# A change to a kernel

A Trainium2 kernel in raw Bass. Each change is traced through the code before it is run; then its result is given, and at the end why.

## The inputs

From the reference program:

~~~python
kernel_name = 'mk_perceiver_d1_seqx_r4_670a15'
~~~

The reference program's inputs, by name, type and shape:

~~~text
x: float32 [4, 256, 256]
ctx_1024: float32 [4, 4096, 256]
L0_xattn_w1_w: float32 [256, 256]
L0_xattn_w1_b: float32 [256]
L0_xattn_w2_w: float32 [256, 512]
L0_xattn_w2_b: float32 [256]
L0_attn_q_w: float32 [256, 256]
L0_attn_q_b: float32 [256]
L0_attn_k_w: float32 [256, 256]
L0_attn_k_b: float32 [256]
L0_attn_v_w: float32 [256, 256]
L0_attn_v_b: float32 [256]
L0_attn_o_w: float32 [256, 256]
L0_attn_o_b: float32 [256]
L0_ffn_gate_w: float32 [8, 256]
L0_ffn_wg: float32 [8, 1024, 256]
L0_ffn_wu: float32 [8, 1024, 256]
L0_ffn_wd: float32 [8, 256, 1024]
~~~

## The kernel

This version passes the check below. Parts that the changes do not touch are left out, as marked.

~~~python
import concourse.bass as bass
from concourse import mybir
from contextlib import ExitStack
F32 = mybir.dt.float32
F32R = mybir.dt.float32r
I32 = mybir.dt.int32
BF16 = mybir.dt.bfloat16
ALU = mybir.AluOpType
ACT = mybir.ActivationFunctionType
X_AXIS = mybir.AxisListType.X
P = 128
BATCH, NTOK, D = 4, 256, 256
KEYS = 4096
TOK = BATCH * NTOK
TILES = TOK // P
TPB = NTOK // P
DUOS = TILES // 2
DC = D // P
KT = KEYS // P
BANK = 512
TPG = BANK // P
CHUNKS = KEYS // BANK
PIECES = KEYS // BANK
PAIR = 2
PAIRS = KT // PAIR
HEADS, DH, WIN = 16, 16, 64
# ... lines 27 to 30 left out
QUAD = 32
QUADS = P // QUAD
# ... lines 33 to 37 left out
E, INNER, TOPK = 8, 1024, 2
IC = INNER // P
MAT = D * INNER // P
NMAT = 3
MATGROUPS = MAT // BANK
SLOT_TILES = (TOK * TOPK + E * (P - 1)) // P
SLOTS = SLOT_TILES * P
SPARE = P // 2
PICKS = TOPK * TILES
RESULTS = TOK * TOPK
WARM = 8
KEPT = STRIPS * HEADS * QUAD
FILLS = ["queries", "keys", "values", "shifted values"]
LAST_NORM, LAST_TURN = 3, 6
LAST_ROWS = [(0, 2), (2, 4), (4, 6), (6, 7), (7, 8)]
# ... lines 53 to 58 stand in the diff
LATE = 7
EARLY = [1, 3]
AHEAD = 4
EPS = 1e-5
# ... lines 63 to 65 left out
EPB = E // BATCH
PPB = EPB * NMAT
STEPS = MAT // BANK
KPI = 2
IPK = IC // KPI
def perceiver(nc, x, ctx, w1_w, w1_b, w2_w, w2_b, q_w, q_b, k_w, k_b, v_w, v_b, o_w, o_b,
              gate_w, wg, wu, wd, out):
    stack = ExitStack()
    with stack:
        def sb(name, cols, dt=F32):
            return stack.enter_context(nc.sbuf_tensor(name, [P, cols], dt))
        def sem(name):
            return stack.enter_context(nc.semaphore(name))
        up_dram = nc.dram_tensor("turned_up", [E, D, 2 * INNER], F32).ap()
        down_dram = nc.dram_tensor("turned_down", [E, P, MAT], F32).ap()
# ... lines 81 to 105 left out
        _, pT_f, _, headsT_f = cut(region_s, [TILES * D, 4 * BANK, DC * TOK, DC * TOK])
# ... lines 107 to 109 left out
        w_up = [region_a[:, n * 2 * MAT:(n + 1) * 2 * MAT] for n in range(2)]
        w_down = [region_a[:, (4 + n) * MAT:(5 + n) * MAT] for n in range(2)]
        x3n_f, place_row_f, x3nT_f, _ = cut(region_s, [TILES * D, PICKS * P, DC * TOK, DC * TOK])
# ... lines 113 to 115 left out
        hid = [x3nT_f[:, n * INNER:(n + 1) * INNER] for n in range(2)]
        *xg, hidT0, hidT1, yt0, yt1, silu0, silu1 = cut(region_w, [D] * AHEAD + [INNER] * 2 + [D] * 2 + [INNER] * 2)
        hidT, yt, silu = [hidT0, hidT1], [yt0, yt1], [silu0, silu1]
# ... lines 119 to 125 left out
            return [stack.enter_context(nc.sbuf_tensor(f"{name}_{part}", [P, cols], F32R)) for part in ("high", "low")]
# ... lines 127 to 132 left out
        w_hi, w_lo = [t[:, :].rearrange("p (r c n) -> p r c n", r=3, c=DC) for t in wide_parts]
# ... lines 134 to 141 left out
        zeros = sb("zeros", D + 1)[:, :]
        row_numbers, spare_row, way_base = sb("row_numbers", P), sb("spare_row", 1), sb("way_base", PICKS)
        priority, tile_start = sb("priority", E), sb("tile_start", SLOT_TILES)
# ... lines 145 to 183 left out
        prob, prob_rest = sb("prob", PICKS), sb("prob_rest", PICKS)
# ... lines 185 to 187 left out
        prob_parts = sb("prob_parts", PARTS * PICKS, BF16)[:, :].rearrange("p (v i) -> p v i", v=PARTS)
# ... lines 189 to 195 left out
        first = sb("first_tile", E)
        tileno = sb("tile_numbers", SLOT_TILES)
        owner = sb("owner", SLOT_TILES, I32)
        begun = sb("begun", SLOT_TILES * (E - 1))[:, :].rearrange("p (j e) -> p j e", j=SLOT_TILES)
        psum = stack.enter_context(nc.psum_tensor("psum", [P, 8 * BANK], F32))
        bank = [psum[:, n * BANK:(n + 1) * BANK] for n in range(8)]
# ... lines 202 to 207 left out
        ctx_loaded = [[sem(f"ctx_loaded{n}_{q}") for q in range(4)] for n in range(2)]
# ... lines 209 to 236 left out
        x3_ready, bias3_ready = [sem(f"x3_ready{s}") for s in range(len(LAST_ROWS))], sem("bias3_ready")
        probs_placed, weights_found = sem("probs_placed"), sem("weights_found")
        rows_stored, places_ready, inverse_done = sem("rows_stored"), sem("places_ready"), sem("inverse_done")
        tokens_ready, owner_ready = sem("tokens_ready"), sem("owner_ready")
        up_loaded = [sem(f"up_loaded{n}") for n in range(2)]
# ... lines 242 to 244 left out
        high_ready, low_ready = sem("high_ready"), sem("low_ready")
        g_done, u_done = sem("g_done"), sem("u_done")
        silu_ready, hid_ready = sem("silu_ready"), sem("hid_ready")
# ... lines 248 to 256 left out
        def seen_scores():
            return psum[:, 0:QUADS * BANK].rearrange("p (j n) -> p j n", j=QUADS)[:, :, 0:SIDES * P].rearrange(
                "p j (a k) -> p j a k", a=SIDES)
        def values_of(b, a, strips):
# ... lines 261 to 266 stand in the diff
            return cols.rearrange("p (h a) -> p h a", a=1).broadcast_to([P, HPC, P])
        small = [(w1_nat.rearrange("p (c n) -> p c n", c=DC), w1_w.rearrange("(c p) n -> p c n", p=P)),
                 (w2_nat.rearrange("p (c n) -> p c n", c=DC), w2_w.rearrange("(c p) n -> p c n", p=P)),
                 (q_nat.rearrange("p (c n) -> p c n", c=DC), q_w.rearrange("(c p) n -> p c n", p=P)),
# ... lines 271 to 273 left out
        biases = [(obr[:, :], o_b.rearrange("(a n) -> a n", a=1).broadcast_to([P, D]))]
        for c in range(DC):
            biases.append((gwT[:, c, :], gate_w[:, c * P:(c + 1) * P].rearrange("e p -> p e")))
        biases += [(cols[:, :], b.rearrange("(c p) -> p c", p=P)) for cols, b in ((qbc, q_b), (kbc, k_b), (vbc, v_b))]
# ... lines 278 to 280 left out
        def _(sp):
# ... lines 282 to 284 left out
            small.insert(3, (b2r[:, :], w2_b.rearrange("(a n) -> a n", a=1).broadcast_to([P, D])))
            with nc.allow_non_contiguous_dma(reason="a small column, once"):
                for (dst, src), loaded in zip(small, [w1_loaded, b1_loaded, w2_loaded, b2_loaded] + [small_loaded] * (len(small) - 4)):
                    sp.dma_start(dst, src).then_inc(loaded, 16)
            def load_ctx(b, n, quarters):
                src = ctx[b].rearrange("(p t) d -> p t d", p=P)
                for q in quarters:
                    t = slice(q * KT // 4, (q + 1) * KT // 4)
# ... lines 293 to 304 left out
            def store_piece(b, k):
# ... lines 306 to 308 left out
                for a in range(QUADS):
                    rows = w_turn[k % 2][a * QUAD:(a + 1) * QUAD, :]
                    if m < 2:
                        dst = up_dram[e, :, m * INNER:(m + 1) * INNER].rearrange("(b r) (a n) -> a r b n", r=QUAD, a=QUADS)[a]
                        src = rows.rearrange("r (b n) -> r b n", b=DC * QUADS)
# ... lines 314 to 319 left out
            sp.dma_start(x3_dram[TOK:TOK + SPARE, :], zeros[0:SPARE, 0:D]).then_inc(zero_stored, 16)
# ... lines 321 to 335 left out
            for n in range(2):
                sp.wait_ge(w_stored[n], 16 * QUADS * E * NMAT // 2 + FIRST)
# ... lines 338 to 341 left out
            def load_up(j):
                n = j % 2
                rows = expert_of(up_dram, j)
                if j >= 2:
                    sp.wait_ge(low_ready, (j - 1) * 4)
                sp.dma_start(w_up[n].rearrange("p (c n) -> p c n", c=DC), rows.rearrange("a (c p) n -> p (a c) n", p=P)).then_inc(up_loaded[n], 16)
            def load_down(j):
                n = j % 2
                rows = expert_of(down_dram, j)
                if j >= 2:
                    sp.wait_ge(y_done, j - 1)
                sp.dma_start(w_down[n], rows.rearrange("a p n -> p (a n)")).then_inc(down_loaded[n], 16)
# ... lines 354 to 362 left out
            sp.wait_ge(owner_ready, 1)
# ... lines 364 to 368 left out
            for n in range(2):
                sp.wait_ge(y_stored[n], 16 * ((SLOT_TILES + 1 - n) // 2))
# ... lines 371 to 378 left out
        def _(pool):
            for room in rooms:
                pool.sem_inc(room, FIRST)
            nc.gpsimd.memset(zeros, 0.0).then_inc(consts, 1)
# ... lines 383 to 408 left out
            nc.gpsimd.affine_select(out=lower_i, in_=lower_i, compare_op=ALU.is_gt, fill=0.0, base=0,
                                    pattern=[[1, E], [-1, E]], channel_multiplier=0).then_inc(consts, 1)
# ... lines 411 to 431 left out
            for t in range(TPB):
                nc.gpsimd.tensor_copy(mask_b[t][:, :].rearrange("p (a k) -> p a k", a=SIDES),
                                      mask[t][:, :].rearrange("p (a k) -> p a k", a=1).broadcast_to([P, SIDES, P])).then_inc(masks_ready, 1)
# ... lines 435 to 437 left out
            def root(b):
                two = slice(2 * b, 2 * b + 2)
                pool.wait_ge(var_ready, DUOS + b + 1)
                nc.gpsimd.tensor_tensor(sd[:, two], mv[:, two, 1], eps_c[:, :].broadcast_to([P, 2]), ALU.add).then_inc(sd_ready, 1)
                pool.wait_ge(sd_ready, DUOS + b + 1)
                nc.gpsimd.tensor_tensor(rstd[:, two], sd[:, two], minus_half[:, :].broadcast_to([P, 2]), ALU.pow).then_inc(rstd_ready, 1)
            def rows_normed(b):
                root(b)
                pool.wait_ge(rstd_ready, b + 1)
                for t in range(TPB):
                    at = b * TPB + t
                    nc.gpsimd.tensor_scalar(x2n[:, t, :], xr[:, at, :], mv[:, at, 0:1], rstd[:, at:at + 1],
                                            ALU.subtract, ALU.mult).then_inc(xn_ready, 1)
# ... lines 451 to 454 left out
                nc.gpsimd.tensor_tensor(part, part, obr[:, :].rearrange("p (a d) -> p a d", a=1).broadcast_to([P, TPB, D]),
                                        ALU.add).then_inc(biased, 1)
            pool.wait_ge(setup_act, 11)
            queries_high_part(0)
            for b in range(BATCH):
# ... lines 460 to 465 left out
                for g in range(PAIRS):
# ... lines 467 to 479 left out
                    nc.gpsimd.tensor_tensor(val_lo[:, g % 4], ctx_sb[n][:, g * PAIR:(g + 1) * PAIR, :], val_hi[:, g % 4].bitcast(F32),
                                            ALU.subtract).then_inc(val_ready, 1)
# ... lines 482 to 485 left out
            for n, (b, u) in enumerate(WORK):
                pool.wait_ge(inv_ready, n + 1)
                nc.gpsimd.tensor_tensor(local[u], local[u], over_keys(hinv[:, u, :]), ALU.mult).then_inc(normed, 1)
                if n == LAST_NORM:
                    rows_normed(BATCH - 1)
            for s in range(2):
                pool.wait_ge(rstd3_ready, s + 1)
                for t in range(*LAST_ROWS[s]):
                    nc.gpsimd.tensor_scalar(x3n[:, t, :], xr[:, t, :], mv[:, t, 0:1], rstd[:, t:t + 1],
                                            ALU.subtract, ALU.mult).then_inc(x3_ready[s], 1)
            def gather_rows(j):
# ... lines 497 to 499 left out
                pool.indirect_dma_start(
                    out=xg[n], out_offset=None,
                    in_=x3_dram, in_offset=bass.IndirectOffsetOnAxis(ap=token[:, j:j + 1], axis=0)).then_inc(xg_loaded[n], 16)
            def store_results(j):
# ... lines 504 to 508 left out
                nc.gpsimd.tensor_tensor(pool_pause[:, 0:1], zeros[:, 0:1], zeros[:, 0:1], ALU.add).then_inc(paused, 1)
# ... lines 510 to 522 left out
        def _(act):
# ... lines 524 to 527 left out
            def turned_norm(k, dst, banks, done, at, out):
                deviation(k, 0)
                for s in range(DUOS):
# ... lines 531 to 533 left out
                    copy(dst[:, :, 2 * s * P:(2 * s + 2) * P], bank[banks[s]].rearrange("p (c n) -> p c n", c=DC)).then_inc(out, 1)
            def copy(dst, src):
                return nc.scalar.activation(dst, src, ACT.Copy)
# ... lines 537 to 539 left out
            for s, dst in enumerate((w1T, w2T[:, 0:DC, :], w2T[:, DC:2 * DC, :])):
                act.wait_ge(setup_done, DUOS + s + 1)
                copy(dst, bank[s].rearrange("p (c n) -> p c n", c=DC)).then_inc(setup_act, 1)
# ... lines 543 to 545 left out
            for s in range(4):
                act.wait_ge(setup_done, 8 + s)
                kc, half = s // 2, s % 2
                nc.scalar.activation(bfT[:, kc, half * BANK:(half + 1) * BANK], bank[(2, 7, 0, 1)[s]], ACT.Identity,
                                     bias=b1c[:, kc:kc + 1], scale=float(D) ** -0.5).then_inc(setup_act, 1)
            for s, dst in enumerate((qwT, kwT, vwT, owT)):
                act.wait_ge(setup_done, 16 + s)
                copy(dst, bank[(2, 7, 3, 4)[s]].rearrange("p (c n) -> p c n", c=DC)).then_inc(setup_act, 1)
            nc.scalar.activation(act_pause[:, 1:2], zeros[:, 0:1], ACT.Exp)
            def rows_turned(b):
                act.wait_ge(x2_turned, b + 1)
                copy(x2nT[:, :, b * NTOK:(b + 1) * NTOK], bank[7].rearrange("p (c n) -> p c n", c=DC)).then_inc(x2T_ready, 1)
            for i in range(BATCH // 2):
                for n in range(2):
                    b = i * 2 + n
                    def ctx_out(ch):
                        for c in range(DC):
# ... lines 563 to 567 left out
                            copy(ctxT_hi[:, ch % 2, c, :], bank[4 * (ch % 2) + c]).then_inc(ctxT_high, 1)
# ... lines 569 to 574 left out
                    def values_high(g):
# ... lines 576 to 579 left out
                        copy(val_hi[:, g % 4], ctx_sb[n][:, g * PAIR:(g + 1) * PAIR, :]).then_inc(val_high_act, 1)
# ... lines 581 to 588 left out
                    for g in range(PAIRS):
                        act.wait_ge(probs_turned, b * PAIRS + g + 1 + FIRST)
                        act.wait_ge(pv_done, b * PAIRS + max(g - 1, 0) + FIRST)
                        copy(pT_hi[:, g % 2], probs_bank(g).rearrange("p (k n) -> p k n", k=PAIR)).then_inc(probsT_high, 1)
# ... lines 593 to 599 left out
            def project_out(b, f):
                act.wait_ge(proj_done, b * len(FILLS) + f + 1)
                cols = slice(b * NTOK, (b + 1) * NTOK)
                for c in range(DC):
                    part = bank[7][:, c * NTOK:(c + 1) * NTOK]
                    if f == 0:
                        last = nc.scalar.activation(qT[:, c, cols], part, ACT.Identity, bias=qbc[:, c:c + 1])
                    elif f == 1:
                        for a in range(SIDES):
                            last = nc.scalar.activation(k_side[:, a, c, cols], part, ACT.Identity, bias=kb_side[a][:, c:c + 1],
                                                        scale=side[:, a:a + 1])
                    else:
                        act.wait_ge(zeroed, 2)
                        strips, width = ((slice(0, STRIPS, 2), BANK), (slice(1, 2), D))[f - 2]
                        last = copy(values_of(b, c, strips), values_from(bank[7][:, 0:width], c))
# ... lines 615 to 619 left out
            def local_evict(n):
                b, u = WORK[n]
                for g in range(GROUPS):
                    at = GROUP0[n] + g
                    act.wait_ge(local_turned, at + 1)
                    copy(pT[:, at % 4], bank[4 + at % 2].rearrange("p (k n) -> p k n", k=TPG)).then_inc(localT_ready, 1)
# ... lines 626 to 631 left out
            def root3(s):
                part = slice(*LAST_ROWS[s])
                act.wait_ge(var_ready, 2 * DUOS + s + 1)
                nc.scalar.activation(sd[:, part], mv[:, part, 1], ACT.Sqrt, bias=eps_c[:, :]).then_inc(sd3_ready, 1)
            def rows_turned3(s):
# ... lines 637 to 642 stand in the diff
            project_out(1, 1)
            local_softmax(2)
            for n in range(len(WORK)):
                local_evict(n)
                if n == len(WORK) - 2:
                    root3(0)
# ... lines 649 to 654 stand in the diff
                    nc.scalar.activation(act_pause[:, 2:3], zeros[:, 0:1], ACT.Sqrt)
                if n == LAST_TURN:
                    rows_turned(BATCH - 1)
                if n in FILL_AT:
                    project_out(*FILL_AT[n])
            root3(2)
            rows_turned3(0)
            root3(3)
# ... lines 663 to 703 stand in the diff
        @block.vector
        def _(dve):
            step = [0]
            def then(ins):
                step[0] += 1
                ins.then_inc(dve_step, 1)
                dve.wait_ge(dve_step, step[0])
            def statistics(two):
                for t in two:
                    last = nc.vector.bn_stats(bn[:, t, :], xr[:, t, :])
                then(last)
# ... lines 715 to 717 left out
            def normalise(k, s, dst):
                two = slice(2 * s, 2 * s + 2)
                dve.wait_ge(sd_ready, k * DUOS + s + 1)
                then(nc.vector.reciprocal(rstd[:, two], sd[:, two]))
                for t in range(2 * s, 2 * s + 2):
                    nc.vector.tensor_scalar(dst[:, t, :], xr[:, t, :], mv[:, t, 0:1], rstd[:, t:t + 1],
                                            ALU.subtract, ALU.mult).then_inc(xn_ready, 1)
# ... lines 725 to 732 left out
            for s in range(4):
                dve.wait_ge(setup_done, 12 + s)
                part = xr[:, 2 * s:2 * s + 2, :]
                then(nc.vector.tensor_tensor(part, part, bank[3 + s].rearrange("p (t d) -> p t d", t=2), ALU.add))
                if s == 0:
                    dve.wait_ge(b2_loaded, 16)
                nc.vector.tensor_tensor(part, part, b2r[:, :].rearrange("p (a d) -> p a d", a=1).broadcast_to([P, 2, D]),
                                        ALU.add).then_inc(setup_dve, 1)
            def key_sides():
                dve.wait_ge(biases_loaded, 16 * len(biases))
                then(nc.vector.tensor_reduce(side[:, :], head_rows[:, :].rearrange("p (j a) -> p a j", a=SIDES), axis=X_AXIS, op=ALU.add))
                for a in range(SIDES):
                    for c in range(DC):
                        nc.vector.tensor_tensor(kb_side[a][:, c:c + 1], kbc[:, c:c + 1], side[:, a:a + 1], ALU.mult).then_inc(sides_ready, 1)
                dve.wait_ge(sides_ready, SIDES * DC)
            def first_queries():
                dve.wait_ge(proj_done, 1)
                for c in range(DC):
                    last = nc.vector.tensor_scalar(qT[:, c, 0:NTOK], bank[2][:, c * NTOK:(c + 1) * NTOK], qbc[:, c:c + 1], None, ALU.add)
# ... lines 752 to 766 left out
            def local_max(n):
                b, u = WORK[n]
                dve.wait_ge(local_done, n + 1)
                nc.vector.tensor_reduce(hmax[:, u, :], seen_scores(), axis=X_AXIS, op=ALU.max).then_inc(row_max, 1)
# ... lines 771 to 773 left out
                nc.vector.tensor_tensor(by_quad(local[u]), seen_scores(), by_quad(over_keys(hmax[:, u, :])),
                                        ALU.subtract).then_inc(less_max, 1)
            def local_sum(n):
                b, u = WORK[n]
                dve.wait_ge(local_exp, n + 1)
                nc.vector.tensor_reduce(hsum[:, u, :], local[u], axis=X_AXIS, op=ALU.add).then_inc(row_sum, 1)
                dve.wait_ge(row_sum, n + 1)
                nc.vector.reciprocal(hinv[:, u, :], hsum[:, u, :]).then_inc(inv_ready, 1)
            for i in range(BATCH // 2):
                for n in range(2):
                    b = i * 2 + n
                    def ctx_low(b, ch):
                        for c in range(DC):
                            dve.wait_ge(ctxT_high, b * (CHUNKS * DC) + (ch * DC + c + 1))
                            nc.vector.tensor_tensor(ctxT_lo[:, ch % 2, c, :], bank[4 * (ch % 2) + c], ctxT_hi[:, ch % 2, c, :].bitcast(F32),
                                                    ALU.subtract).then_inc(ctxT_ready, 1)
                    def queries_low(i):
                        for m in range(2):
                            dve.wait_ge(queries_high, i * 2 + m + 1)
                            nc.vector.tensor_tensor(bf_lo[:, m], bfT[:, :, (2 * i + m) * NTOK:(2 * i + m + 1) * NTOK],
                                                    bf_hi[:, m].bitcast(F32), ALU.subtract).then_inc(queries_ready, 1)
# ... lines 795 to 798 left out
                    def turn_weights(s):
# ... lines 800 to 804 left out
                        if k % NMAT < 2:
                            rows = w_nat[k % 2].rearrange("p (q b r) -> p b q r", b=STEPS * 2, r=QUAD)[:, 2 * part:2 * part + 2]
                            turned = w_turn[k % 2].rearrange("p (b q r) -> p b q r", b=STEPS * 2, r=QUAD)[:, 2 * part:2 * part + 2]
                        else:
                            rows = w_nat[k % 2].rearrange("p (c q j r) -> p q j c r", c=DC, q=STEPS, r=QUAD)[:, part]
                            turned = w_turn[k % 2].rearrange("p (q j c r) -> p q j c r", c=DC, q=STEPS, r=QUAD)[:, part]
                        nc.vector.transpose(turned, rows).then_inc(w_turned, 1)
                    for ch in range(CHUNKS):
                        if ch + 1 < CHUNKS:
                            ctx_low(b, ch + 1)
                        for t in range(TPB):
# ... lines 816 to 818 left out
                            if ch == CHUNKS - 1:
                                dve.wait_ge(scores_out, b * (CHUNKS * TPB) + ch * TPB + t + 1 + FIRST)
                                nc.vector.tensor_reduce(nmax[:, t:t + 1], cmax[:, t, :], axis=X_AXIS, op=ALU.max, negate=True).then_inc(max_ready, 1)
# ... lines 822 to 825 left out
                    def probs_low(g):
                        dve.wait_ge(probsT_high, b * PAIRS + g + 1)
                        nc.vector.tensor_tensor(pT_lo[:, g % 2], probs_bank(g).rearrange("p (k n) -> p k n", k=PAIR), pT_hi[:, g % 2].bitcast(F32),
                                                ALU.subtract).then_inc(probsT_ready, 1)
# ... lines 830 to 847 left out
                    then(nc.vector.tensor_reduce(lsum[:, :], lpart, axis=X_AXIS, op=ALU.add))
                    then(nc.vector.reciprocal(linv[:, :], lsum[:, :]))
# ... lines 850 to 858 left out
                    for t in range(TPB):
                        part = xr[:, b * TPB + t, :]
                        last = nc.vector.scalar_tensor_tensor(out=part, in0=bank[6][:, t * D:(t + 1) * D], scalar=linv[:, t:t + 1], in1=part,
                                                              op0=ALU.mult, op1=ALU.add)
# ... lines 863 to 866 left out
            def output(s):
                t0, t1 = LAST_ROWS[s]
# ... lines 869 to 871 left out
                nc.vector.tensor_tensor(part, part, bank[ROWS_BANK[s]][:, 0:(t1 - t0) * D].rearrange("p (t d) -> p t d", t=t1 - t0),
                                        ALU.add).then_inc(heads_added, 1)
                dve.wait_ge(heads_added, s + 1)
                statistics(range(t0, t1))
            def inverse_root(s):
                part = slice(*LAST_ROWS[s])
                dve.wait_ge(sd3_ready, s + 1)
                nc.vector.reciprocal(rstd[:, part], sd[:, part]).then_inc(rstd3_ready, 1)
            def normalise_rows(s):
                inverse_root(s)
                dve.wait_ge(rstd3_ready, s + 1)
                for t in range(*LAST_ROWS[s]):
                    nc.vector.tensor_scalar(x3n[:, t, :], xr[:, t, :], mv[:, t, 0:1], rstd[:, t:t + 1],
                                            ALU.subtract, ALU.mult).then_inc(x3_ready[s], 1)
# ... lines 886 to 888 left out
            for n in range(len(WORK)):
                if n + 1 < len(WORK):
                    local_sum(n + 1)
                if n + LOOK < len(WORK):
# ... lines 893 to 904 stand in the diff
            nc.vector.scalar_tensor_tensor(out=shift[:, part], in0=mv[:, part, 0], scalar=-1.0, in1=rstd[:, part],
                                           op0=ALU.mult, op1=ALU.mult).then_inc(bias3_ready, 1)
# ... lines 907 to 912 stand in the diff
                return col[:, :].rearrange("p (t a) -> p t a", a=1).broadcast_to([P, TILES, E])
            ranked = priority[:, :].rearrange("p (a e) -> p a e", a=1).broadcast_to([P, TILES, E])
            for n in range(TOPK):
                left = (seen, less_top)[n]
                then(nc.vector.tensor_reduce(top[n][:, :], left, axis=X_AXIS, op=ALU.max))
                then(nc.vector.tensor_tensor(level, left, over_e(top[n]), ALU.is_equal))
                then(nc.vector.tensor_tensor(level, level, ranked, ALU.mult))
                then(nc.vector.tensor_reduce(winner[n][:, :], level, axis=X_AXIS, op=ALU.max))
                nc.vector.tensor_tensor(nth[:, n, 0:TILES, :], ranked, over_e(winner[n]), ALU.is_equal).then_inc(picks_ready, 1)
                dve.wait_ge(picks_ready, n + 1)
# ... lines 923 to 932 stand in the diff
                                         steps[:, :].rearrange("p (a k) -> p a k", a=1).broadcast_to([P, E, E]), ALU.is_gt))
# ... lines 934 to 939 stand in the diff
                last = nc.vector.tensor_tensor(picked[:, n], level, nth[:, n, 0:TILES, :], ALU.mult)
            then(last)
            with nc.allow_low_precision(reason="one whole number below 4096 and zeros"):
                then(nc.vector.tensor_reduce(slot[:, :], picked.rearrange("p n t e -> p (n t) e"), axis=X_AXIS, op=ALU.add))
            nc.vector.tensor_scalar(row_i[:, :], slot[:, :], P - 1, None, ALU.bitwise_and)
            then(nc.vector.tensor_scalar(tile_i[:, :], slot[:, :], P.bit_length() - 1, None, ALU.logical_shift_right))
            def per_pick(cols, n):
                return cols.rearrange("p (i a) -> p i a", a=1).broadcast_to([P, cols.shape[1], n])
            nc.vector.tensor_tensor(ways[:, :, 0], way_base[:, :], row_i[:, :], ALU.subtract)
            then(nc.vector.tensor_tensor(is_tile, tileno[:, :].rearrange("p (a j) -> p a j", a=1).broadcast_to([P, PICKS, SLOT_TILES]),
                                         per_pick(tile_i[:, :], SLOT_TILES), ALU.is_equal))
            for v in range(2):
                nc.vector.tensor_tensor(place_tile[:, :, v, :], is_tile, ways[:, :, v:v + 1].broadcast_to([P, PICKS, SLOT_TILES]), ALU.mult)
            for n in range(TOPK):
# ... lines 954 to 993 stand in the diff
                    dve.wait_ge(tokens_ready, 2)
                if j > 1:
                    dve.wait_ge(y_stored[n], 16 * (j // 2))
                nc.vector.tensor_scalar(yt[n], bank[6][:, 0:D], weight[:, j:j + 1], None, ALU.mult).then_inc(y_ready, 1)
            tile_xgT(0, 0)
            dve.wait_ge(weights_found, 1)
            nc.vector.tensor_reduce(weight[:, :], bank[6][:, 0:PARTS * SLOT_TILES].rearrange("p (v j) -> p j v", v=PARTS),
# ... lines 1001 to 1012 stand in the diff
            for t in range(TILES):
                dve.wait_ge(y_loaded[t], 16)
                then(nc.vector.tensor_tensor(x3n[:, t, :], y_of[:, t, 0, :], y_of[:, t, 1, :], ALU.add))
                nc.vector.tensor_tensor(x3n[:, t, :], x3n[:, t, :], xr[:, t, :], ALU.add).then_inc(out_ready, 1)
        @block.tensor
        def _(pe):
# ... lines 1019 to 1027 left out
            for _ in range(WARM):
                nc.tensor.matmul(bank[7][:, 0:D], zeros[:, 0:P], zeros[:, 0:D], start=True, stop=True)
# ... lines 1030 to 1042 left out
            for s in range(4):
                kc, half = s // 2, s % 2
                for c in range(DC):
                    last = nc.tensor.matmul(bank[(2, 7, 0, 1)[s]], w1T[:, c, kc * P:(kc + 1) * P], xnT[:, c, half * BANK:(half + 1) * BANK],
# ... lines 1047 to 1068 left out
            def project(b, f, out):
                cols = slice(b * NTOK, (b + 1) * NTOK)
                for h in range(2):
                    for c in range(DC):
                        if f == 3:
                            if h == 1:
                                continue
                            rows, w = x2nT[:, c, b * NTOK + WIN:b * NTOK + WIN + P], vwT[:, c, :]
                        elif f < 2:
                            rows, w = (qwT, kwT)[f][:, c, h * P:(h + 1) * P], x2nT[:, c, cols]
                        else:
                            rows, w = x2nT[:, c, b * NTOK + h * P:b * NTOK + (h + 1) * P], vwT[:, c, :]
                        last = nc.tensor.matmul(out[:, h * NTOK:(h + 1) * NTOK], rows, w, start=c == 0, stop=c == DC - 1)
                last.then_inc(proj_done, 1)
            def local_score(n):
# ... lines 1084 to 1089 left out
                first = b * NTOK + t * P
# ... lines 1091 to 1225 left out
            def output_rows(s):
# ... lines 1227 to 1231 left out
                t0, t1 = LAST_ROWS[s]
# ... lines 1233 to 1237 left out
            def rows_turn3(s):
                t0, t1 = LAST_ROWS[s]
# ... lines 1240 to 1265 left out
            def logits(s):
                pe.wait_ge(p3_act, s + 1)
                for t in range(*LAST_ROWS[s]):
                    for c in range(DC):
                        last = nc.tensor.matmul(bank[4][:, t * E:(t + 1) * E], x3nT[:, c, t * P:(t + 1) * P], gwT[:, c, :],
                                                start=c == 0, stop=c == DC - 1)
                return last
            rows_turn3(0)
            output_rows(4)
# ... lines 1275 to 1283 stand in the diff
                pe.wait_ge(picks_ready, n + 1)
                ranks = bank[5][:, 0:BLOCKS * E].rearrange("p (t e) -> p t e", t=BLOCKS)
                nc.tensor.matmul(ranks, earlier[:, :], nth[:, n], start=n == 0, stop=False)
                for t in range(TILES):
                    last = nc.tensor.matmul(ranks[:, t + 1:], ones[:, :], nth[:, n, t:t + 1, :].broadcast_to([P, TILES - t, E]),
                                            start=False, stop=n == TOPK - 1 and t == TILES - 1)
            last.then_inc(ranks_done, 1)
            for n in range(TOPK):
                pe.wait_ge(places_ready, n + 1)
                for i in range(n * TILES, (n + 1) * TILES):
# ... lines 1294 to 1299 stand in the diff
                                        start=i == 0, stop=i == PICKS - 1)
            last.then_inc(weights_found, 1)
            def tile_turn(j):
                n = j % AHEAD
# ... lines 1304 to 1309 left out
            def turn_hid(j, n):
                pe.wait_ge(hid_ready, j + 1)
                if j > 0:
                    pe.wait_ge(hidT_ready, j * 2)
                for half in range(2):
                    for k in range(TPG):
                        at = (half * TPG + k) * P
                        last = turn(bank[4 + half][:, k * P:(k + 1) * P], hid[n][:, at:at + P])
                    last.then_inc(hid_turned, 1)
            def tile_up(j, n):
                for g in range(2 * DC):
                    pe.wait_ge(low_ready, j * 4 + g + 1)
                    if g == 0:
                        pe.wait_ge(xgT_ready, j + 1)
                        if j > 0:
                            pe.wait_ge(silu_ready, j * 2)
                    elif g == 2 and j > 0:
                        pe.wait_ge(hid_ready, j)
                    for c in range(DC):
# ... lines 1329 to 1335 stand in the diff
                        turn_hid(j - 1, 1 - n)
            def tile_down(j, n):
                pe.wait_ge(down_loaded[n], 16 * (j // 2 + 1))
                if j > 0:
                    pe.wait_ge(y_ready, j)
                for ic in range(IC):
                    if ic % TPG == 0:
                        pe.wait_ge(hidT_ready, j * 2 + ic // TPG + 1)
                    rows = w_down[n].rearrange("p (a k q c r) -> p q k c a r", a=QUADS, k=KPI, q=QUADS, c=DC)[:, ic // KPI, ic % KPI]
# ... lines 1345 to 1353 stand in the diff
                if j + 1 < SLOT_TILES:
                    tile_turn(j + 1)
                if j > 0:
                    tile_down(j - 1, 1 - n)
            turn_hid(SLOT_TILES - 1, 0)
            tile_down(SLOT_TILES - 1, 0)
# ... lines 1360 to 1376 left out
~~~

## The check

Each version is built for the chip and then run in the instruction-level simulator with its race detector on. The run must end, and the outputs must be finite and agree with the reference within bounds. A version can fail by a data race, a semaphore race, a deadlock, NaN or inf, wrong values, a read of memory that it has not written, or a refusal by the build. The simulator fills memory that was never written with NaN and refuses most reads of bytes that still belong to an earlier tile.

## Change 1, to the kernel above

~~~diff
--- before.py
+++ after.py
@@ -53,6 +53,8 @@
 ROWS_BANK = [7, 0, 1, 2, 3]
 ROWS_HEADS = [len(UNITS), 2 * len(UNITS), 3 * len(UNITS), len(WORK) - 2, len(WORK)]
 BLOCKS = TILES + 1
+WARM_ROUTED = [4, 1, 1]
+RING = 3
 PARTS = 3
 FILL_AT = {0: (1, 2), 1: (1, 3), 2: (2, 0), 3: (2, 1), 4: (2, 2), 5: (2, 3), 7: (3, 0), 8: (3, 1), 9: (3, 2), 10: (3, 3)}
 HIGH_ACT = [1, 5, 9, 13]
@@ -261,6 +263,9 @@
             return v_wide[:, b * STRIPS:(b + 1) * STRIPS][:, strips, a::SIDES, a * DH:(a + 1) * DH]
         def values_from(part, a):
             return part.rearrange("p (t h d) -> p t h d", h=HEADS, d=DH)[:, :, a::SIDES, :]
+        def group_of(k):
+            j, g = divmod(k, 2 * DC)
+            return w_up[j % 2].rearrange("p (c m n) -> p m c n", m=2, c=DC)[:, g // 2, :, g % 2 * BANK:(g % 2 + 1) * BANK]
         def by_quad(part):
             return part.rearrange("p (j a) k -> p j a k", a=SIDES)
         def over_keys(cols):
@@ -637,6 +642,11 @@
                 t0, t1 = LAST_ROWS[s]
                 act.wait_ge(p3_done, s + 1)
                 copy(x3nT[:, :, t0 * P:t1 * P], bank[ROWS_BANK[s]][:, 0:DC * (t1 - t0) * P].rearrange("p (c n) -> p c n", c=DC)).then_inc(p3_act, 1)
+            def high(k):
+                if k >= RING:
+                    j, g = divmod(k - RING, 2 * DC)
+                    act.wait_ge((g_done, u_done)[g // 2], j * 2 + g % 2 + 1)
+                copy(w_hi[:, k % RING], group_of(k)).then_inc(high_ready, 1)
             local_softmax(0)
             project_out(1, 0)
             local_softmax(1)
@@ -649,6 +659,8 @@
                 local_out(n)
                 if n == len(WORK) - 2:
                     root3(1)
+                    act.wait_ge(up_loaded[0], 16)
+                    high(0)
                 if n + LOOK < len(WORK):
                     local_softmax(n + LOOK)
                 if n + LOOK == len(WORK) - 1:
@@ -663,41 +675,36 @@
             act.wait_ge(bias3_ready, 1)
             for t in range(*LAST_ROWS[2]):
                 nc.scalar.activation(x3n[:, t, :], xr[:, t, :], ACT.Identity, bias=shift[:, t:t + 1], scale=rstd[:, t:t + 1]).then_inc(x3_ready[2], 1)
+            rows_turned3(1)
             root3(4)
-            for s in range(1, len(LAST_ROWS)):
+            for s in range(2, len(LAST_ROWS)):
                 rows_turned3(s)
+            high(1)
             nc.scalar.activation(act_pause[:, 3:4], zeros[:, 0:1], ACT.Exp)
-            def group_of(n, g):
-                return w_up[n].rearrange("p (c m n) -> p m c n", m=2, c=DC)[:, g // 2, :, g % 2 * BANK:(g % 2 + 1) * BANK]
-            def high(n, g):
-                copy(w_hi[:, g % 3], group_of(n, g)).then_inc(high_ready, 1)
             def tile_step(j):
                 n = j % 2
-                act.wait_ge(g_done, j * 2 + 1)
-                high(n, 3)
+                high(4 * j + 3)
                 if j > 0:
                     act.wait_ge(hid_ready, j)
                 nc.scalar.activation(silu[n][:, 0:BANK], bank[0], ACT.Silu).then_inc(silu_ready, 1)
                 act.wait_ge(g_done, j * 2 + 2)
                 nc.scalar.activation(silu[n][:, BANK:INNER], bank[1], ACT.Silu).then_inc(silu_ready, 1)
+                if j + 1 < SLOT_TILES:
+                    act.wait_ge(up_loaded[1 - n], 16 * ((j + 1) // 2 + 1))
+                    high(4 * j + 4)
                 if j > 0:
                     tile_hidT(j - 1, 1 - n)
                 if j + 1 < SLOT_TILES:
-                    act.wait_ge(up_loaded[1 - n], 16 * ((j + 1) // 2 + 1))
-                    act.wait_ge(u_done, j * 2 + 2)
-                    for g in range(3):
-                        high(1 - n, g)
+                    high(4 * j + 5)
+                    high(4 * j + 6)
             def tile_hidT(j, n):
                 for half in range(2):
                     act.wait_ge(hid_turned, j * 2 + half + 1)
                     copy(hidT[n][:, half * BANK:(half + 1) * BANK], bank[4 + half]).then_inc(hidT_ready, 1)
-            act.wait_ge(up_loaded[0], 16)
-            high(0, 0)
+            high(2)
             act.wait_ge(behind_ready, 1)
             nc.scalar.activation(behind[:, :], behind[:, :], ACT.Exp).then_inc(gate_exp, 1)
             nc.scalar.activation(act_pause[:, 4:5], zeros[:, 0:1], ACT.Silu)
-            high(0, 1)
-            high(0, 2)
             for j in range(SLOT_TILES):
                 tile_step(j)
             tile_hidT(SLOT_TILES - 1, 0)
@@ -893,12 +900,16 @@
                     local_max(n + LOOK)
                 if n == 0:
                     statistics(range(TILES - TPB, TILES))
+            def low(k):
+                dve.wait_ge(high_ready, k + 1)
+                nc.vector.tensor_tensor(w_lo[:, k % RING], group_of(k), w_hi[:, k % RING].bitcast(F32), ALU.subtract).then_inc(low_ready, 1)
             output(0)
             output(1)
             inverse_root(0)
             output(2)
             inverse_root(1)
             output(3)
+            low(0)
             inverse_root(2)
             dve.wait_ge(rstd3_ready, 3)
             part = slice(*LAST_ROWS[2])
@@ -907,6 +918,7 @@
             output(4)
             normalise_rows(3)
             normalise_rows(4)
+            low(1)
             dve.wait_ge(p3_done, len(LAST_ROWS) + 1)
             seen = bank[4][:, 0:TILES * E].rearrange("p (t e) -> p t e", t=TILES)
             def over_e(col):
@@ -923,10 +935,6 @@
                 if n == 0:
                     then(nc.vector.scalar_tensor_tensor(out=less_top, in0=nth[:, 0, 0:TILES, :], scalar=LOWEST, in1=seen, op0=ALU.mult, op1=ALU.add))
             nc.vector.tensor_tensor(behind[:, :], top[1][:, :], top[0][:, :], ALU.subtract).then_inc(behind_ready, 1)
-            def low(n, g, count):
-                dve.wait_ge(high_ready, count)
-                whole = w_up[n].rearrange("p (c m n) -> p m c n", m=2, c=DC)[:, g // 2, :, g % 2 * BANK:(g % 2 + 1) * BANK]
-                nc.vector.tensor_tensor(w_lo[:, g % 3], whole, w_hi[:, g % 3].bitcast(F32), ALU.subtract).then_inc(low_ready, 1)
             dve.wait_ge(ranks_done, 1)
             counts = bank[5][:, TILES * E:BLOCKS * E]
             then(nc.vector.tensor_tensor(started, counts.rearrange("p (e a) -> p e a", a=1).broadcast_to([P, E, E]),
@@ -934,6 +942,10 @@
             then(nc.vector.tensor_reduce(need[:, :], started, axis=X_AXIS, op=ALU.add))
             then(nc.vector.tensor_tensor(started, need[:, :].rearrange("p (a f) -> p a f", a=1).broadcast_to([P, E, E]), lower_i, ALU.mult))
             then(nc.vector.tensor_reduce(first[:, :], started, axis=X_AXIS, op=ALU.add))
+            then(nc.vector.tensor_tensor(begun, tile_start[:, :].rearrange("p (j a) -> p j a", a=1).broadcast_to([P, SLOT_TILES, E - 1]),
+                                         first[:, 1:E].rearrange("p (a e) -> p a e", a=1).broadcast_to([P, SLOT_TILES, E - 1]), ALU.is_ge))
+            with nc.allow_low_precision(reason="a count up to 7"):
+                nc.vector.tensor_reduce(owner[:, :], begun, axis=X_AXIS, op=ALU.add).then_inc(owner_ready, 1)
             then(nc.vector.tensor_tensor(level, bank[5][:, 0:TILES * E].rearrange("p (t e) -> p t e", t=TILES),
                                          first[:, :].rearrange("p (a e) -> p a e", a=1).broadcast_to([P, TILES, E]), ALU.add))
             for n in range(TOPK):
@@ -954,40 +966,33 @@
                 half = slice(n * TILES, (n + 1) * TILES)
                 nc.vector.tensor_tensor(place_row[:, half, :], row_numbers[:, :].rearrange("p (a r) -> p a r", a=1).broadcast_to([P, TILES, P]),
                                         per_pick(row_i[:, half], P), ALU.is_equal).then_inc(places_ready, 1)
-            then(nc.vector.tensor_tensor(begun, tile_start[:, :].rearrange("p (j a) -> p j a", a=1).broadcast_to([P, SLOT_TILES, E - 1]),
-                                         first[:, 1:E].rearrange("p (a e) -> p a e", a=1).broadcast_to([P, SLOT_TILES, E - 1]), ALU.is_ge))
-            with nc.allow_low_precision(reason="a count up to 7"):
-                nc.vector.tensor_reduce(owner[:, :], begun, axis=X_AXIS, op=ALU.add).then_inc(owner_ready, 1)
             dve.wait_ge(gate_exp, 1)
             then(nc.vector.tensor_scalar(gsum[:, :], behind[:, :], 1.0, None, ALU.add))
             then(nc.vector.reciprocal(prob[:, 0:TILES], gsum[:, :]))
             then(nc.vector.tensor_tensor(prob[:, TILES:PICKS], behind[:, :], prob[:, 0:TILES], ALU.mult))
-            then(nc.vector.tensor_copy(prob_parts[:, 0], prob[:, :]))
-            then(nc.vector.tensor_tensor(prob_rest[:, :], prob[:, :], prob_parts[:, 0], ALU.subtract))
-            then(nc.vector.tensor_copy(prob_parts[:, 1], prob_rest[:, :]))
-            then(nc.vector.tensor_tensor(prob_parts[:, 2], prob_rest[:, :], prob_parts[:, 1], ALU.subtract))
             dve.wait_ge(inverse_done, 1)
             found = bank[6][:, 0:2 * SLOT_TILES].rearrange("p (v j) -> p v j", v=2)
             then(nc.vector.tensor_scalar(beside[:, :], found[:, 0], spare_row[:, :], None, ALU.add))
             then(nc.vector.tensor_tensor(target[:, :], beside[:, :], found[:, 1], ALU.add))
             nc.vector.tensor_scalar(token[:, :], target[:, :], 1, None, ALU.logical_shift_right).then_inc(tokens_ready, 1)
+            then(nc.vector.tensor_copy(prob_parts[:, 0], prob[:, :]))
+            then(nc.vector.tensor_tensor(prob_rest[:, :], prob[:, :], prob_parts[:, 0], ALU.subtract))
+            then(nc.vector.tensor_copy(prob_parts[:, 1], prob_rest[:, :]))
+            then(nc.vector.tensor_tensor(prob_parts[:, 2], prob_rest[:, :], prob_parts[:, 1], ALU.subtract))
             for v in range(PARTS):
                 last = nc.vector.tensor_tensor(place_prob[:, :, v, :], is_tile, per_pick(prob_parts[:, v], SLOT_TILES), ALU.mult)
             last.then_inc(probs_placed, 1)
-            for g in range(3):
-                low(0, g, g + 1)
+            low(2)
             def tile_xgT(j, n):
                 dve.wait_ge(xg_turned, j + 1)
                 nc.vector.tensor_copy(xgT_hi[:, n], bank[7][:, 0:DC * P]).then_inc(xgT_high, 1)
                 dve.wait_ge(xgT_high, j + 1)
                 nc.vector.tensor_tensor(xgT_lo[:, n], bank[7][:, 0:DC * P], xgT_hi[:, n].bitcast(F32), ALU.subtract).then_inc(xgT_ready, 1)
-            def tile_hid(j, n):
-                for half in range(2):
-                    dve.wait_ge(silu_ready, j * 2 + half + 1)
-                    dve.wait_ge(u_done, j * 2 + half + 1)
-                    cols = slice(half * BANK, (half + 1) * BANK)
-                    last = nc.vector.tensor_tensor(hid[n][:, cols], silu[n][:, cols], bank[2 + half], ALU.mult)
-                last.then_inc(hid_ready, 1)
+            def tile_hid(j, n, half):
+                dve.wait_ge(silu_ready, j * 2 + half + 1)
+                dve.wait_ge(u_done, j * 2 + half + 1)
+                cols = slice(half * BANK, (half + 1) * BANK)
+                return nc.vector.tensor_tensor(hid[n][:, cols], silu[n][:, cols], bank[2 + half], ALU.mult)
             def tile_y(j, n):
                 dve.wait_ge(y_done, j + 1)
                 if j == 0:
@@ -1001,12 +1006,16 @@
                                     axis=X_AXIS, op=ALU.add).then_inc(tokens_ready, 1)
             for j in range(SLOT_TILES):
                 n = j % 2
-                low(n, 3, j * 4 + 4)
-                tile_hid(j, n)
+                low(4 * j + 3)
+                if j + 1 < SLOT_TILES:
+                    low(4 * j + 4)
+                tile_hid(j, n, 0)
+                if j + 1 < SLOT_TILES:
+                    low(4 * j + 5)
+                tile_hid(j, n, 1).then_inc(hid_ready, 1)
                 if j + 1 < SLOT_TILES:
                     tile_xgT(j + 1, 1 - n)
-                    for g in range(3):
-                        low(1 - n, g, (j + 1) * 4 + g + 1)
+                    low(4 * j + 6)
                 if j > 0:
                     tile_y(j - 1, 1 - n)
             tile_y(SLOT_TILES - 1, 0)
@@ -1275,9 +1284,10 @@
             rows_turn3(1)
             logits(0)
             rows_turn3(2)
+            logits(1)
             rows_turn3(3)
             rows_turn3(4)
-            for s in range(1, len(LAST_ROWS)):
+            for s in range(2, len(LAST_ROWS)):
                 last = logits(s)
             last.then_inc(p3_done, 1)
             for n in range(TOPK):
@@ -1294,6 +1304,10 @@
                     last = nc.tensor.matmul(bank[6][:, 0:2 * SLOT_TILES], place_row[:, i, :], place_tile[:, i].rearrange("p v j -> p (v j)"),
                                             start=i == 0, stop=i == PICKS - 1)
             last.then_inc(inverse_done, 1)
+            def keep_warm(times):
+                for _ in range(times):
+                    nc.tensor.matmul(bank[7][:, 0:D], zeros[:, 0:P], zeros[:, 0:D], start=True, stop=True)
+            keep_warm(WARM_ROUTED[0])
             pe.wait_ge(probs_placed, 1)
             for i in range(PICKS):
                 last = nc.tensor.matmul(bank[6][:, 0:PARTS * SLOT_TILES], place_row[:, i, :], place_prob[:, i].rearrange("p v j -> p (v j)"),
@@ -1329,7 +1343,7 @@
                         cols = slice(c * P, (c + 1) * P)
                         parts = ((xgT_lo, w_hi), (xgT_hi, w_lo), (xgT_hi, w_hi))
                         for m, (rows, w) in enumerate(parts):
-                            last = nc.tensor.matmul(bank[g], rows[:, n, cols], w[:, g % 3, c, :],
+                            last = nc.tensor.matmul(bank[g], rows[:, n, cols], w[:, (4 * j + g) % RING, c, :],
                                                     start=c == 0 and m == 0, stop=c == DC - 1 and m == len(parts) - 1)
                     last.then_inc((g_done, u_done)[g // 2], 1)
                     if g == 1 and j > 0:
@@ -1345,9 +1359,10 @@
                     last = nc.tensor.matmul(bank[6][:, 0:D], hidT[n][:, ic * P:(ic + 1) * P], rows,
                                             start=ic == 0, stop=ic == IC - 1)
                 last.then_inc(y_done, 1)
-            for _ in range(WARM // 2):
-                nc.tensor.matmul(bank[7][:, 0:D], zeros[:, 0:P], zeros[:, 0:D], start=True, stop=True)
+            keep_warm(WARM_ROUTED[1])
             tile_turn(0)
+            for _ in range(WARM_ROUTED[2]):
+                nc.tensor.matmul(bank[5][:, 0:D], zeros[:, 0:P], zeros[:, 0:D], start=True, stop=True)
             for j in range(SLOT_TILES):
                 n = j % 2
                 tile_up(j, n)
~~~

### Trace

1. The hunks, in the diff's order.
   - Constants: `WARM_ROUTED = [4, 1, 1]` and `RING = 3`.
   - `group_of(k)` is now global, over the columns of `w_up[j % 2]`.
   - ACT gets `high(k)` with a wait on `g_done`/`u_done`. `high(0)` moves to trip `len(WORK) - 2`, after a wait on `up_loaded[0]`.
   - ACT tail: `rows_turned3(1)` goes before `root3(4)`, and `high(1)` and `high(2)` move. `tile_step` is reordered.
   - DVE gets `low(k)`. `low(0)` follows `output(3)`, and `low(1)` follows `normalise_rows(4)`.
   - DVE routing: `begun`/`owner` move before `level`, and `prob_parts` moves after `token`. `tile_hid` is split in halves with lows between.
   - PE: `logits(1)` comes earlier, warm matmuls go to banks 7 and 5, and the weight slot becomes `(4 * j + g) % RING`.

2. Ring indices. SLOT_TILES = (2048 + 1016) // 128 = 23, so k runs 0..91. ACT issues 0, 1, 2, then per tile 4j+3, 4j+4, 4j+5, 4j+6. At j=0 these are 3..6, at j=10 they are 43..46, and at j=22 only 91. DVE issues the same sequence, so `high_ready >= k + 1` names exactly group k. PE waits `low_ready >= j*4+g+1` and reads slot (4j+g)%3, which is the slot both writers use. The counts and slots agree.

3. Is a slot rewritten while still in use? `high(3)` waits `g_done >= 1` (tile 0, g 0). `high(4)` waits `g_done >= 2`, `high(5)` `u_done >= 1`, `high(6)` `u_done >= 2`, and `high(7)` `g_done >= 3`. Each is the completion of group k-3. That group waited `low_ready >= k-2`, so DVE's read of `w_hi` had completed too. `low(k)` writes `w_lo` only after `high_ready >= k+1`, which inherits the PE completion. The skill's tensor engine page says matmuls complete in program order, so the increment on the group's last matmul covers the group. Closed.

4. Source buffer. `high(4j+4)` follows `act.wait_ge(up_loaded[1 - n], 16 * ((j + 1) // 2 + 1))`: 16 on side 1 at j=0, 32 on side 0 at j=1, and 176 on side 1 at j=10. DVE has no DMA wait of its own but runs behind `high_ready`. `load_up(j)` overwrites after `low_ready >= (j-1)*4`, which covers every group through tile j-2, including both engines' reads. Closed.

5. Steady-state cycle hunt, tile j.
   - PE g=0 needs low 4j, `xgT_ready` j+1 and `silu_ready` 2j, all from the previous trip.
   - ACT: `high(4j+3)` needs g 0. The silus need `hid_ready` j and g 0 and 1. `high(4j+4)` needs g 1 and `load_up(j+1)`.
   - PE's turn of hid j-1 follows g=1 and needs only `hid_ready` j. Then `tile_hidT(j-1)` runs.
   - PE g=2 needs low 4j+2, issued by DVE in the previous trip. `high(4j+5)` needs g 2.
   - PE g=3 needs low 4j+3, which depends only on g 0. `high(4j+6)` needs g 3.
   - DVE: low 4j+3, low 4j+4, hid half 0 (g 2), low 4j+5, hid half 1 (g 3), `tile_xgT(j+1)`, low 4j+6. `tile_turn(j+1)` follows `tile_up(j)`, which needs nothing later in this DVE trip.
   No cycle among the three engines.

6. Does `load_up(j+1)` close a cycle through SP, now that ACT waits for it before `tile_hidT(j-1)`? Its own wait is `low_ready >= j*4`, met by low 4j-1. If `load_down(j)` sits ahead on SP, it needs `y_done >= j-1`. That is `tile_down(j-2)` on PE at trip j-1, whose hidT comes from ACT step j-1. Only `load_down(j+1)` ahead of `load_up(j+1)` would cycle. The issuing lines are left out; the printed waits close no cycle.

7. The early `up_loaded[0]` wait. ACT blocks at trip `len(WORK) - 2`. If `load_up(0)` followed `sp.wait_ge(owner_ready, 1)` or the last `x3` stores, ACT would hang. Lines 354-362, before that wait, and the body of `expert_of` are left out. The printed wait of `load_up(0)` is none, since `j >= 2` fails. The `w_stored` waits ahead of it concern turned weights, and DVE's printed transposes of them stand in the earlier attention loop. No printed line ties tile 0's load to `owner_ready`; this stays an open risk.

8. DVE `low(0)` after `output(3)`: it needs `high_ready` 1, from before ACT's last local trip. The local softmax work of DVE all precedes `output(0)`. ACT's `root3(2)` and `root3(3)` need outputs 2 and 3, both issued before `low(0)`. No cycle. The aliases of `wide_parts` are declared in left-out lines; the printed local path reads neither part.

9. Normalisation tail. `rows_turned3(1)` needs PE's `rows_turn3(1)`, fed by Pool's `x3_ready[1]` after `rstd3_ready` 2, and by `output_rows(4)` ahead of it. None of that needs `root3(4)`. `logits(1)` needs `p3_act` 2, incremented by that same copy. `rows_turn3(2)`, ahead of it, needs x3 rows ACT wrote earlier. `high(1)` follows `rows_turned3(4)`, and DVE issues `normalise_rows(4)` before `low(1)`. The remaining logits use s = 2, 3, 4 and then increment `p3_done` once, so DVE's count of 6 holds. Each logits group has its own 8 columns, and its start and stop matmuls are adjacent in time, so a later start clearing the bank's bits does not disturb a finished sum.

10. Owner moved. `first` is waited by `then` before `begun`, and `begun` before the reduce into `owner`; `begun`, `owner` and `tile_start` are their own tensors. The low-precision guard moved along. The increment sits on the reduce that writes `owner`. DMA of later weights may start earlier, but `ranks_done` already lies behind all logits and local attention; `region_a`'s earlier tenants stand in left-out lines.

11. Probability order. DVE reads bank 6 after `inverse_done`, waits for `target`, then builds `prob_parts`. `probs_placed` comes after those reads, so PE's second write of bank 6 is ordered. `prob` was waited by `then` before, and each parts step is waited. `place_prob` still follows `inverse_done`.

12. Warm matmuls. Bank 7's last outside reader is `rows_turned3(0)`, covered by `logits(0)` waiting `p3_act`. The real turn into bank 7 comes later on PE. Is bank 5 still being read by DVE for `counts` and `level`? Both precede `places_ready`, on which PE waited. `hid_turned` readers come only after later PE writes. Operands are `zeros`, as at the start, 256 columns, within a bank.

13. `tile_hid` split. Half 1 carries the only increment; DVE is strict FIFO, and the `low` between writes `w_lo` only. Half 0 of tile j waits `u_done` 2j+1, after PE turned tile j-2 out of the same `hid[n]`. PE's g=2 and g=3 of the next tile wait `hid_ready`, so banks 2 and 3 are read before rewriting.

14. Weighing. The riskiest access is `high(k)` into a ring slot, closed by `act.wait_ge((g_done, u_done)[g // 2], j * 2 + g % 2 + 1)`. The one residual hazard is a hang through SP's unseen placement of `load_up(0)`. The printed lines show no fault, so the forecast is a pass.

Verdict before the run: it passes the check (chance of passing: 77 in 100).

### Result

The version passed the check. It also gave the right result on a Trainium2 chip.

## Why change 1 passed

A near version deadlocked:

~~~text
DeadlockException: Deadlock detected!
simulate(): machine quiescent with 50 timeline(s) still parked — deadlock:
  core 0 I-1411: parked on SemWait { wait: SyncWait { sync_type: semaphore, id: 216, ant_name: Some("y_ready"), wait_mode: sem_ge_imm, wait_value: Some(1), wait_reg: None }, receive_overhead_ns: 35 }
  core 0 I-2369: parked on SemWait { wait: SyncWait { sync_type: semaphore, id: 209, ant_name: Some("g_done"), wait_mode: sem_ge_imm, wait_value: Some(1), wait_reg: None }, receive_overhead_ns: 8 }
[cut]
~~~

From that version to this one:

~~~diff
--- before.py
+++ after.py
@@ -702,4 +702,5 @@
                     act.wait_ge(hid_turned, j * 2 + half + 1)
                     copy(hidT[n][:, half * BANK:(half + 1) * BANK], bank[4 + half]).then_inc(hidT_ready, 1)
+            high(2)
             act.wait_ge(behind_ready, 1)
             nc.scalar.activation(behind[:, :], behind[:, :], ACT.Exp).then_inc(gate_exp, 1)
~~~

The handover into tile 0 could most easily have broken. ACT must supply group 2 itself, because `tile_step(0)` opens with `high(4 * j + 3)`, that is `high(3)`, which waits `g_done >= 1`. PE raises that count only after group 0's matmuls, and for g = 0 those wait `xgT_ready >= 1`. DVE produces `xgT_ready` in `tile_xgT(0, 0)`, issued after `low(2)`, which waits `high_ready >= 3`. The printed `high(2)` before `act.wait_ge(behind_ready, 1)` gives that third increment without needing any tile 0 result: 2 < `RING`, so it has no reuse wait.

The near version lacks that line. ACT has made two increments, from `high(0)` and `high(1)`. The third would be `high(3)`, parked on `g_done >= 1`. DVE stays at `low(2)`, PE gets no `xgT_ready`, and the cycle closes. The message shows the `g_done` wait for 1 at I-2369. The parked `y_ready` wait for 1 at I-1411 follows, since no tile output is ever made. The DVE and PE waits are not among the printed lines, so those two links are likely, read from the code. The deciding rule is from the code: a wait must have its increments issued ahead of anything that depends on that wait.

The trace in hindsight. Step 2 came nearest: it recounts ACT's and DVE's order as 0, 1, 2, then four per tile. Steps 3 and 5 close ring reuse and the steady state. No step follows tile 0's start through `low(2)` and `tile_xgT(0, 0)`, and step 14 ranks ring reuse highest instead.

Step 4 is false: "176 on side 1 at j=10". The wait is 16 * (11 // 2 + 1) = 96. Step 5 is false: "needs only `hid_ready` j". For j > 1, `turn_hid(j - 1, 1 - n)` also waits `hidT_ready >= 2 * (j - 1)`, supplied by ACT's previous step, so no cycle arises.

Steps 6, 7, 8 and 10 rested partly on left-out lines. The pass settles steps 6 and 7 as to a hang; the aliases of steps 8 and 10 raised no fault in the simulator.

To carry over. When a prefetch ring's fills move across engine queues, trace the first tile separately: each prologue fill that another engine awaits ahead of something that tile's matmuls need must be issued before the first fill that waits on those matmuls.
